# Reordering of the expert weight loads in `expert_tiles`: gate/up and down weights issued separately on the sync queue

A Trainium2 kernel in raw Bass, reviewed for correctness before it was run.

## The reference

~~~python
import numpy as np
import jax
import jax.numpy as jnp
def _softmax(x, axis=-1):
    return jax.nn.softmax(x, axis=axis)
def _gelu(x):
    return jax.nn.gelu(x, approximate=True)
def _silu(x):
    return jax.nn.silu(x)
def _sigmoid(x):
    return jax.nn.sigmoid(x)
def _layernorm(x, axis=-1, eps=1e-05):
    m = jnp.mean(x, axis=axis, keepdims=True)
    v = jnp.var(x, axis=axis, keepdims=True)
    return (x - m) / jnp.sqrt(v + eps)
def _scatter_add(tgt, idx, src, axis=0):
    return tgt.at[idx].add(src)
def _segment_sum(src, seg, n):
    return jax.ops.segment_sum(src, seg, n)
kernel_name = 'mk_xattn_ffn_d2_seqx_r4_553c8e'
def setup_inputs(seed: int=0):
    np.random.seed(seed)
    _w = jnp.asarray
    def _rec_inputs():
        import jax
        import jax.numpy as jnp
        _rk = jax.random.key(seed)
        x = -0.000125 + 0.9999 * jax.random.normal(jax.random.fold_in(_rk, 1), (4, 512, 512), jnp.float32)
        _lenS = 512 - jax.random.randint(jax.random.fold_in(_rk, 7), (4,), 0, max(1, 512 // 4) + 1, jnp.int32)
        _lenS2 = 512 - jax.random.randint(jax.random.fold_in(_rk, 8), (4,), 0, max(1, 512 // 4) + 1, jnp.int32)
        _ctx_2048P = jax.random.normal(jax.random.fold_in(_rk, 11), (4, 16, 512), jnp.float32)
        _ctx_2048c = jax.random.dirichlet(jax.random.fold_in(_rk, 511), 0.3 * jnp.ones((16,), jnp.float32), (4, 512))
        _ctx_2048t = jnp.einsum('bsk,bkd->bsd', _ctx_2048c, _ctx_2048P)
        _ctx_2048t = _ctx_2048t * jax.lax.rsqrt(jnp.mean(jnp.square(_ctx_2048t)) + 1e-12) * 0.953939
        ctx_2048 = -0.00010331 + 0.999899 * (_ctx_2048t + 0.3 * jax.random.normal(jax.random.fold_in(_rk, 611), (4, 512, 512), jnp.float32))
        _validS = jnp.arange(512)[None, :] < _lenS[:, None]
        _validS2 = jnp.arange(512)[None, :] < _lenS2[:, None]
        _causal = jnp.tril(jnp.ones((512, 512), dtype=bool))
        mask_Bx1xS2_ff0 = jnp.where(jnp.ones((4, 1, 512), dtype=bool), 0.0, -1000000000.0).astype(jnp.float32)
        return (x, ctx_2048, mask_Bx1xS2_ff0)
    x, ctx_2048, mask_Bx1xS2_ff0 = _rec_inputs()
    def _L0_xattn_setup():
        import jax, jax.numpy as jnp
        import numpy as np
        FP8_E4M3_MAX = 448.0
        EPS = 1e-12
        def _fp8_quant_dequant(x):
            amax = jnp.max(jnp.abs(x))
            scale = FP8_E4M3_MAX / jnp.maximum(amax, EPS)
            q = jnp.clip(x * scale, -FP8_E4M3_MAX, FP8_E4M3_MAX).astype(jnp.float8_e4m3fn)
            return q.astype(jnp.float32) / scale
        key = jax.random.key(seed)
        k1, k2 = jax.random.split(key)
        B, M, K, N = (32, 128, 512, 512)
        inp = jax.random.normal(k1, (B, M, K), dtype=jnp.float32)
        weight = jax.random.normal(k2, (B, K, N), dtype=jnp.float32)
        bias = jnp.zeros((B, 1, N), dtype=jnp.float32)
        return {'input': inp, 'weight': weight, 'bias': bias}
    _L0_xattn_all = _L0_xattn_setup()
    _L0_xattn_in = {k: v for k, v in _L0_xattn_all.items() if k in ()}
    del _L0_xattn_all
    def _L0_ffn_setup():
        import jax, jax.numpy as jnp
        import numpy as np
        E, K, H, I = (64, 6, 512, 352)
        NS = 2
        IS = NS * I
        CAP = 64
        T_TOKENS = (1, 256)
        SCALE = 0.02
        def _moe_infer(x, gate_w, w_gate, w_up, w_down):
            T = x.shape[0]
            TK = T * K
            logits = x @ gate_w.T
            scores = jax.nn.softmax(logits, axis=-1)
            topk_w, topk_i = jax.lax.top_k(scores, K)
            flat_i = topk_i.reshape(-1)
            flat_w = topk_w.reshape(-1)
            token_ids = jnp.arange(TK, dtype=jnp.int32) // K
            order = jnp.argsort(flat_i)
            sorted_e = flat_i[order]
            counts = jnp.bincount(flat_i, length=E)
            starts = jnp.concatenate([jnp.zeros((1,), counts.dtype), jnp.cumsum(counts)[:-1]])
            pos_sorted = jnp.arange(TK) - starts[sorted_e]
            pos = jnp.zeros((TK,), jnp.int32).at[order].set(pos_sorted.astype(jnp.int32))
            valid = pos < CAP
            slot = jnp.where(valid, pos, CAP)
            buf = jnp.zeros((E, CAP + 1, H), x.dtype).at[flat_i, slot].set(x[token_ids])
            g = jnp.einsum('ech,ehi->eci', buf, w_gate)
            u = jnp.einsum('ech,ehi->eci', buf, w_up)
            y = jnp.einsum('eci,eih->ech', jax.nn.silu(g) * u, w_down)
            out_slots = y[flat_i, slot] * (flat_w * valid)[:, None]
            return out_slots.reshape(T, K, H).sum(axis=1)
        key = jax.random.key(seed)
        ks = jax.random.split(key, 8)
        f32 = jnp.float32
        return {'hidden_states': jax.random.normal(ks[0], (*T_TOKENS, H), f32), 'gate_w': jax.random.normal(ks[1], (E, H), f32) * SCALE, 'w_gate': jax.random.normal(ks[2], (E, H, I), f32) * SCALE, 'w_up': jax.random.normal(ks[3], (E, H, I), f32) * SCALE, 'w_down': jax.random.normal(ks[4], (E, I, H), f32) * SCALE, 'sw_gate': jax.random.normal(ks[5], (H, IS), f32) * SCALE, 'sw_up': jax.random.normal(ks[6], (H, IS), f32) * SCALE, 'sw_down': jax.random.normal(ks[7], (IS, H), f32) * SCALE}
    _L0_ffn_all = _L0_ffn_setup()
    _L0_ffn_in = {k: v for k, v in _L0_ffn_all.items() if k in ('gate_w', 'w_gate', 'w_up', 'w_down', 'sw_gate', 'sw_up', 'sw_down')}
    del _L0_ffn_all
    def _L1_xattn_setup():
        import jax, jax.numpy as jnp
        import numpy as np
        B, S, DIM, HD = (4, 256, 512, 128)
        H = DIM // HD
        GN_EPS = 0.001
        def _decay_masks(n_heads, seq_len):
            gam = 1.0 - 2.0 ** (-5.0 - jnp.arange(n_heads, dtype=jnp.float32))
            idx = jnp.arange(seq_len, dtype=jnp.float32)
            expo = idx[None, :] - idx[:, None]
            D = jnp.where(expo[None, :, :] <= 0, gam[:, None, None] ** expo[None, :, :], 0.0)
            return D / jnp.sqrt(D.sum(axis=-1))[:, None, :]
        key = jax.random.key(seed)
        ks = jax.random.split(key, 8)
        x = jax.random.normal(ks[0], (B, S, DIM), dtype=jnp.float32)
        k = jax.random.normal(ks[1], (B, S, DIM), dtype=jnp.float32)
        v = jax.random.normal(ks[2], (B, S, DIM), dtype=jnp.float32)
        Wh = jax.random.normal(ks[3], (H, HD, HD), dtype=jnp.float32) / np.sqrt(HD)
        wg_w = jax.random.normal(ks[4], (DIM, DIM), dtype=jnp.float32) / np.sqrt(DIM)
        wo_w = jax.random.normal(ks[5], (DIM, DIM), dtype=jnp.float32) / np.sqrt(DIM)
        gn_gamma = jnp.ones((DIM,), dtype=jnp.float32)
        gn_beta = jnp.zeros((DIM,), dtype=jnp.float32)
        return {'x': x, 'k': k, 'v': v, 'Wh': Wh, 'wg_w': wg_w, 'wo_w': wo_w, 'gn_gamma': gn_gamma, 'gn_beta': gn_beta}
    _L1_xattn_all = _L1_xattn_setup()
    _L1_xattn_in = {k: v for k, v in _L1_xattn_all.items() if k in ('Wh', 'wg_w', 'wo_w', 'gn_gamma', 'gn_beta')}
    del _L1_xattn_all
    def _L1_ffn_setup():
        import jax, jax.numpy as jnp
        import numpy as np
        TOP_K = 4
        ROUTED_SCALE = 1.0
        NORM_TOPK = True
        B, S, H = (1, 512, 512)
        E, I = (16, 192)
        IS = 192
        key = jax.random.key(seed)
        ks = jax.random.split(key, 8)
        s = 0.02
        return {'hidden_states': jax.random.normal(ks[0], (B, S, H), jnp.float32), 'router_w': jax.random.normal(ks[1], (E, H), jnp.float32) * s, 'e_bias': jax.random.normal(ks[2], (E,), jnp.float32) * s, 'gate_up_proj': jax.random.normal(ks[3], (E, 2 * I, H), jnp.float32) * s, 'down_proj': jax.random.normal(ks[4], (E, H, I), jnp.float32) * s, 'shared_gate_w': jax.random.normal(ks[5], (IS, H), jnp.float32) * s, 'shared_up_w': jax.random.normal(ks[6], (IS, H), jnp.float32) * s, 'shared_down_w': jax.random.normal(ks[7], (H, IS), jnp.float32) * s}
    _L1_ffn_all = _L1_ffn_setup()
    _L1_ffn_in = {k: v for k, v in _L1_ffn_all.items() if k in ('router_w', 'e_bias', 'gate_up_proj', 'down_proj', 'shared_gate_w', 'shared_up_w', 'shared_down_w')}
    del _L1_ffn_all
    return {'x': x, 'ctx_2048': ctx_2048, 'mask_Bx1xS2_ff0': mask_Bx1xS2_ff0, 'L0_ffn_gate_w': _L0_ffn_in['gate_w'], 'L0_ffn_w_gate': _L0_ffn_in['w_gate'], 'L0_ffn_w_up': _L0_ffn_in['w_up'], 'L0_ffn_w_down': _L0_ffn_in['w_down'], 'L0_ffn_sw_gate': _L0_ffn_in['sw_gate'], 'L0_ffn_sw_up': _L0_ffn_in['sw_up'], 'L0_ffn_sw_down': _L0_ffn_in['sw_down'], 'L1_xattn_Wh': _L1_xattn_in['Wh'], 'L1_xattn_wg_w': _L1_xattn_in['wg_w'], 'L1_xattn_wo_w': _L1_xattn_in['wo_w'], 'L1_xattn_gn_gamma': _L1_xattn_in['gn_gamma'], 'L1_xattn_gn_beta': _L1_xattn_in['gn_beta'], 'L1_ffn_router_w': _L1_ffn_in['router_w'], 'L1_ffn_e_bias': _L1_ffn_in['e_bias'], 'L1_ffn_gate_up_proj': _L1_ffn_in['gate_up_proj'], 'L1_ffn_down_proj': _L1_ffn_in['down_proj'], 'L1_ffn_shared_gate_w': _L1_ffn_in['shared_gate_w'], 'L1_ffn_shared_up_w': _L1_ffn_in['shared_up_w'], 'L1_ffn_shared_down_w': _L1_ffn_in['shared_down_w']}
def reference(x, ctx_2048, mask_Bx1xS2_ff0, L0_ffn_gate_w, L0_ffn_w_gate, L0_ffn_w_up, L0_ffn_w_down, L0_ffn_sw_gate, L0_ffn_sw_up, L0_ffn_sw_down, L1_xattn_Wh, L1_xattn_wg_w, L1_xattn_wo_w, L1_xattn_gn_gamma, L1_xattn_gn_beta, L1_ffn_router_w, L1_ffn_e_bias, L1_ffn_gate_up_proj, L1_ffn_down_proj, L1_ffn_shared_gate_w, L1_ffn_shared_up_w, L1_ffn_shared_down_w):
    import jax
    import jax.numpy as jnp
    def _L0_xattn_ref(input, weight, bias):
        import jax, jax.numpy as jnp
        import numpy as np
        FP8_E4M3_MAX = 448.0
        EPS = 1e-12
        def _fp8_quant_dequant(x):
            amax = jnp.max(jnp.abs(x))
            scale = FP8_E4M3_MAX / jnp.maximum(amax, EPS)
            q = jnp.clip(x * scale, -FP8_E4M3_MAX, FP8_E4M3_MAX).astype(jnp.float8_e4m3fn)
            return q.astype(jnp.float32) / scale
        x_dq = _fp8_quant_dequant(input)
        w_dq = _fp8_quant_dequant(weight)
        out = jnp.einsum('bmk,bkn->bmn', x_dq, w_dq)
        out = out + bias
        return out
    def _L0_ffn_ref(hidden_states, gate_w, w_gate, w_up, w_down, sw_gate, sw_up, sw_down):
        import jax, jax.numpy as jnp
        import numpy as np
        E, K, H, I = (64, 6, 512, 352)
        NS = 2
        IS = NS * I
        CAP = 64
        T_TOKENS = (1, 256)
        SCALE = 0.02
        def _moe_infer(x, gate_w, w_gate, w_up, w_down):
            T = x.shape[0]
            TK = T * K
            logits = x @ gate_w.T
            scores = jax.nn.softmax(logits, axis=-1)
            topk_w, topk_i = jax.lax.top_k(scores, K)
            flat_i = topk_i.reshape(-1)
            flat_w = topk_w.reshape(-1)
            token_ids = jnp.arange(TK, dtype=jnp.int32) // K
            order = jnp.argsort(flat_i)
            sorted_e = flat_i[order]
            counts = jnp.bincount(flat_i, length=E)
            starts = jnp.concatenate([jnp.zeros((1,), counts.dtype), jnp.cumsum(counts)[:-1]])
            pos_sorted = jnp.arange(TK) - starts[sorted_e]
            pos = jnp.zeros((TK,), jnp.int32).at[order].set(pos_sorted.astype(jnp.int32))
            valid = pos < CAP
            slot = jnp.where(valid, pos, CAP)
            buf = jnp.zeros((E, CAP + 1, H), x.dtype).at[flat_i, slot].set(x[token_ids])
            g = jnp.einsum('ech,ehi->eci', buf, w_gate)
            u = jnp.einsum('ech,ehi->eci', buf, w_up)
            y = jnp.einsum('eci,eih->ech', jax.nn.silu(g) * u, w_down)
            out_slots = y[flat_i, slot] * (flat_w * valid)[:, None]
            return out_slots.reshape(T, K, H).sum(axis=1)
        orig_shape = hidden_states.shape
        x = hidden_states.reshape(-1, orig_shape[-1])
        y = _moe_infer(x, gate_w, w_gate, w_up, w_down).reshape(orig_shape)
        shared = jax.nn.silu(hidden_states @ sw_gate) * (hidden_states @ sw_up) @ sw_down
        return y + shared
    def _L1_xattn_ref(x, k, v, Wh, wg_w, wo_w, gn_gamma, gn_beta):
        import jax, jax.numpy as jnp
        import numpy as np
        B, S, DIM, HD = (4, 256, 512, 128)
        H = DIM // HD
        GN_EPS = 0.001
        def _decay_masks(n_heads, seq_len):
            gam = 1.0 - 2.0 ** (-5.0 - jnp.arange(n_heads, dtype=jnp.float32))
            idx = jnp.arange(seq_len, dtype=jnp.float32)
            expo = idx[None, :] - idx[:, None]
            D = jnp.where(expo[None, :, :] <= 0, gam[:, None, None] ** expo[None, :, :], 0.0)
            return D / jnp.sqrt(D.sum(axis=-1))[:, None, :]
        b, s, dim = x.shape
        h, hd, _ = Wh.shape
        xh = x.reshape(b, s, h, hd)
        kh = k.reshape(b, s, h, hd)
        vh = v.reshape(b, s, h, hd)
        Q = jnp.einsum('bshd,hde->bshe', xh, Wh)
        K = jnp.einsum('bshd,hde->bshe', kh, Wh)
        V = jnp.einsum('bshd,hde->bshe', vh, Wh)
        scores = jnp.einsum('bshe,bthe->bhst', Q, K) / jnp.sqrt(jnp.float32(hd))
        Dn = _decay_masks(h, s)
        masked = scores * Dn[None, :, :, :]
        A = jnp.maximum(jnp.abs(masked.sum(axis=0)), 1.0)
        O = jnp.einsum('hst,bthe->bshe', A, V).reshape(b, s, dim)
        mu = O.mean(axis=-1, keepdims=True)
        var = O.var(axis=-1, keepdims=True)
        Y = (O - mu) / jnp.sqrt(var + GN_EPS) * gn_gamma + gn_beta
        W = jax.nn.relu(x @ wg_w)
        return W * Y @ wo_w
    def _L1_ffn_ref(hidden_states, router_w, e_bias, gate_up_proj, down_proj, shared_gate_w, shared_up_w, shared_down_w):
        import jax, jax.numpy as jnp
        import numpy as np
        TOP_K = 4
        ROUTED_SCALE = 1.0
        NORM_TOPK = True
        B, S, H = (1, 512, 512)
        E, I = (16, 192)
        IS = 192
        orig_shape = hidden_states.shape
        x = hidden_states.reshape(-1, orig_shape[-1])
        T = x.shape[0]
        scores = jax.nn.sigmoid(x @ router_w.T)
        _, topk_idx = jax.lax.top_k(scores + e_bias[None, :], TOP_K)
        topk_w = jnp.take_along_axis(scores, topk_idx, axis=1)
        if NORM_TOPK:
            topk_w = topk_w / (topk_w.sum(axis=-1, keepdims=True) + 1e-20)
        topk_w = topk_w * ROUTED_SCALE
        combine = jnp.zeros((T, E), x.dtype).at[jnp.arange(T)[:, None], topk_idx].add(topk_w)
        def step(acc, xs):
            gu_w, d_w, c = xs
            gu = x @ gu_w.T
            g, u = jnp.split(gu, 2, axis=1)
            y = jax.nn.silu(g) * u @ d_w.T
            return (acc + c[:, None] * y, None)
        routed, _ = jax.lax.scan(step, jnp.zeros_like(x), (gate_up_proj, down_proj, combine.T))
        shared = jax.nn.silu(x @ shared_gate_w.T) * (x @ shared_up_w.T) @ shared_down_w.T
        return (routed + shared).reshape(orig_shape)
    x = x + _L0_xattn_ref(_layernorm(x, axis=-1), ctx_2048, mask_Bx1xS2_ff0)
    x = x + _L0_ffn_ref(_layernorm(x, axis=-1), L0_ffn_gate_w, L0_ffn_w_gate, L0_ffn_w_up, L0_ffn_w_down, L0_ffn_sw_gate, L0_ffn_sw_up, L0_ffn_sw_down)
    x = x + _L1_xattn_ref(_layernorm(x, axis=-1), ctx_2048, ctx_2048, L1_xattn_Wh, L1_xattn_wg_w, L1_xattn_wo_w, L1_xattn_gn_gamma, L1_xattn_gn_beta)
    x = x + _L1_ffn_ref(_layernorm(x, axis=-1), L1_ffn_router_w, L1_ffn_e_bias, L1_ffn_gate_up_proj, L1_ffn_down_proj, L1_ffn_shared_gate_w, L1_ffn_shared_up_w, L1_ffn_shared_down_w)
    return x
_drawn_inputs = setup_inputs
def setup_inputs(seed=0):
    import zlib
    import numpy as np
    out = dict(_drawn_inputs(seed))
    spreads = {'L1_xattn_gn_gamma': (1.0, 0.6), 'L1_xattn_gn_beta': (0.0, 2.0)}
    factors = {'L0_ffn_gate_w': 8.0,
     'L0_ffn_w_gate': 8.0,
     'L0_ffn_w_up': 8.0,
     'L0_ffn_w_down': 8.0,
     'L0_ffn_sw_gate': 8.0,
     'L0_ffn_sw_up': 8.0,
     'L0_ffn_sw_down': 8.0,
     'L1_ffn_router_w': 8.0,
     'L1_ffn_e_bias': 8.0,
     'L1_ffn_gate_up_proj': 8.0,
     'L1_ffn_down_proj': 8.0,
     'L1_ffn_shared_gate_w': 8.0,
     'L1_ffn_shared_up_w': 8.0,
     'L1_ffn_shared_down_w': 8.0}
    for name, (base, spread) in spreads.items():
        noise = np.random.default_rng([zlib.crc32(name.encode()), seed]).standard_normal(out[name].shape)
        drawn = base * np.exp(spread * noise) if base else spread * noise
        out[name] = jnp.asarray(drawn.astype(out[name].dtype))
    for name, factor in factors.items():
        out[name] = (out[name] * factor).astype(out[name].dtype)
    return out
~~~

## The kernel before

This version passed the check below.

Parts that the change does not touch are left out, as marked.

~~~python
import numpy as np
import concourse.bass as bass
from concourse import mybir
from contextlib import ExitStack
F32 = mybir.dt.float32
BF16 = mybir.dt.bfloat16
I32 = mybir.dt.int32
U32 = mybir.dt.uint32
ALU = mybir.AluOpType
ACT = mybir.ActivationFunctionType
AX = mybir.AxisListType
P = 128
B = 4
S = 512
D = 512
T = B * S
NT = T // P
KC = D // P
TB = S // P
LN_EPS = 1e-5
GN_EPS = 1e-3
FP8_MAX = 448.0
MIN_NORMAL = 2.0 ** -6
EXPONENT_BITS = 0x7F800000
SNAP = 1.5 * 2.0 ** 20
E0, K0, I0, CAP = 64, 6, 352, 64
E1, K1, I1 = 16, 4, 192
IS0, IS1 = 2 * I0, I1
NH, HD = 4, 128
N_TILES0 = E0 * CAP // P
N_TILES1 = T * K1 // P + E1
AHEAD = 2
SKIPPED = 1 << 20
C_ID, C_UP, C_IOTA, C_TOK, C_START = 0, 128, 256, 320, 336
C_ALL = C_START + N_TILES1
def chunks(width):
    return [(c, min(P, width - c)) for c in range(0, width, P)]
class Chain:
    def __init__(self, eng, sem):
# ... lines 40 to 44 left out
class Program:
    def __init__(self, nc, dram, ctx):
        self.nc, self.dram, self.ctx, self.sems = nc, dram, ctx, []
        self.bank = [ctx.enter_context(nc.psum_tensor(f"bank{i}", [P, 512], F32)) for i in range(8)]
# ... lines 49 to 52 left out
        self.ones = self.sb(ctx, "ones", [P, P], BF16)
        self.tile_expert = self.sb(ctx, "tile_expert", [P, N_TILES1], I32)
        self.ident = self.const[:, C_ID:C_ID + P]
    def sb(self, ctx, name, shape, dt=F32):
        return ctx.enter_context(self.nc.sbuf_tensor(name, shape, dt))
    def sem(self, name):
        self.sems.append(self.nc.alloc_semaphore(name=name))
        return self.sems[-1]
    def clear_semaphores(self):
        self.nc.clear_and_free_semaphores(self.sems)
# ... lines 63 to 70 left out
def cross_attention(pg):
    nc, x, bank = pg.nc, pg.x, pg.bank
    with ExitStack() as ctx:
        def sb(name, shape, dt=F32):
            return pg.sb(ctx, "xa_" + name, shape, dt)
        c = sb("context", [P, NT, S])
        xh = sb("normed", [P, NT, D])
# ... lines 78 to 116 left out
        bankb = [bank[i][:, :].bitcast(BF16)[:, 0:KC * P].rearrange("p (k t) -> p k t", k=KC) for i in (0, 1)]
        with nc.Block() as block:
            @block.sync
            def _(sp):
# ... lines 121 to 136 left out
            def _(pool):
# ... lines 138 to 144 left out
                pool.wait_ge(row_max, 1)
                nc.gpsimd.partition_all_reduce(amax[:], amp[:], P, bass.bass_isa.ReduceOp.max).then_inc(all_max, 1)
            @block.scalar
            def _(act):
# ... lines 149 to 158 left out
            def _(v):
# ... lines 160 to 164 left out
                for b in range(B):
# ... lines 166 to 182 left out
                    nc.vector.tensor_reduce(am[:, 0, b:b + 1], xh[:, four, :], AX.XY, ALU.max,
                                            apply_absolute_value=True)
                for b in range(B):
                    v.wait_ge(c_in[b], 16)
                    last = nc.vector.tensor_reduce(am[:, 1, b:b + 1], c[:, TB * b:TB * b + TB, :], AX.XY, ALU.max,
                                                   apply_absolute_value=True)
                link(last)
                nc.vector.tensor_reduce(amp[:], am[:], AX.X, ALU.max).then_inc(row_max, 1)
# ... lines 191 to 250 left out
def layernorm(pg, name, rows=None):
    nc, x, bank = pg.nc, pg.x, pg.bank
    with ExitStack() as ctx:
        xh = pg.sb(ctx, name + "_normed", [P, 4, D])
        stats = pg.sb(ctx, name + "_stats", [P, NT, 6])
# ... lines 256 to 266 left out
        stored = [pg.sem(f"{name}_stored{i}") for i in range(4)]
        with nc.Block() as block:
            @block.vector
            def _(v):
# ... lines 271 to 314 left out
def route_and_share(pg, layer, out=None):
    nc, x, xnT, bank, dram = pg.nc, pg.x, pg.xnT, pg.bank, pg.dram
    first = layer == 0
    E, K, W = (E0, K0, IS0) if first else (E1, K1, IS1)
    parts = chunks(W)
    NP = len(parts)
    name = f"r{layer}_"
    groups = T // 512
    slot_list = dram[f"list{layer}"]
    n_slots = (N_TILES0 if first else N_TILES1) * P
    with ExitStack() as ctx:
        def sb(n, shape, dt=F32):
            return pg.sb(ctx, name + n, shape, dt)
        router = sb("router", [P, KC, E])
        gate_up = sb("gate_up", [P, KC, 2 * W])
# ... lines 330 to 347 left out
        ends_i = sb("ends_i", [P, E], I32)
        te = sb("te", [P, N_TILES1]) if not first else None
        after = sb("after", [P, N_TILES1, E]) if not first else None
        tok = sb("tok", [P, NT, 1], I32)
        slots = sb("slots", [P, NT, K], I32)
# ... lines 353 to 356 left out
        gate_in = pg.sem(name + "gate_in")
        down_in = pg.sem(name + "down_in")
        bias_in = pg.sem(name + "bias_in")
        dve = pg.sem(name + "dve")
# ... lines 361 to 376 left out
        scattered = [pg.sem(f"{name}scattered{i}") for i in range(2)]
        with nc.Block() as block:
            @block.sync
            def _(sp):
                sp.dma_start(router[:], dram[f"router{layer}"]).then_inc(router_in, 16)
                if not first:
                    sp.dma_start(bias[:], dram["e_bias"]).then_inc(bias_in, 16)
                sp.dma_start(gate_up[:], dram[f"shared_gate_up{layer}"]).then_inc(gate_in, 16)
                for c, (o, w) in enumerate(parts):
                    sp.dma_start(down[0:w, c, :], dram[f"shared_down{layer}"][o:o + w, :]).then_inc(down_in, 16)
                if out is not None:
                    with sp.Fori(0, NT) as n:
                        sp.wait_ge(summed, n + 1)
                        sp.dma_start(out[bass.ds(n * P, P), :], x[:, n, :]).then_inc(x_stored, 16)
                    sp.wait_ge(x_stored, 16 * NT)
            @block.tensor
            def _(pe):
# ... lines 394 to 401 left out
                pe.wait_ge(gate_in, 16)
                pe.wait_ge(down_in, 16 * NP)
                def group(g):
                    for c, (o, w) in enumerate(parts):
# ... lines 406 to 409 left out
                        for half in range(2):
                            for k in range(KC):
                                last = nc.tensor.matmul(bank[2 * (c % 2) + half][0:w, :],
                                                        gate_up[:, k, half * W + o:half * W + o + w],
                                                        xnT[:, k, bass.ds(g * 512, 512)],
                                                        start=(k == 0), stop=(k == KC - 1))
                        last.then_inc(gated, 1)
# ... lines 417 to 425 left out
                pe.wait_ge(masks_ready, 1)
                for h in range(NT // per_bank if E == E0 else 1):
                    tiles = slice(h * per_bank, min(NT, (h + 1) * per_bank))
                    cols = (tiles.stop - tiles.start) * E
                    nc.tensor.matmul(bank[6 + h][:, 0:cols], pg.up[:], mask[:, tiles, :], start=True, stop=False)
                    last = nc.tensor.matmul(bank[6 + h][:, 0:cols], pg.ones[:], before[:, tiles, :],
                                            start=False, stop=True)
                if not first:
                    last = nc.tensor.matmul(bank[7][:, 0:E], pg.ones[:], before[:, NT, :], start=True, stop=True)
                last.then_inc(pos_ready, 1)
                with pe.Fori(1, groups) as g:
                    group(g)
            @block.scalar
            def _(act):
                def silus(g):
                    for c, (o, w) in enumerate(parts):
# ... lines 442 to 444 left out
                        nc.scalar.activation(silu[0:w, c % 2, :], bank[2 * (c % 2)][0:w, :], ACT.Silu).then_inc(silued, 1)
                if not first:
                    act.wait_ge(logits_copied, 1)
                    nc.scalar.activation(logits[:], logits[:], ACT.Sigmoid).then_inc(sig_ready, 1)
                silus(0)
                if first:
                    act.wait_ge(shifted, 1)
                    nc.scalar.activation(value[:], value[:], ACT.Exp)
                    nc.scalar.activation(top[:], top[:], ACT.Exp).then_inc(exp_ready, 1)
                with act.Fori(1, groups) as g:
                    silus(g)
            @block.vector
            def _(v):
# ... lines 458 to 472 left out
                if E == E0:
# ... lines 474 to 477 left out
                    ranked = logits
                else:
                    nc.vector.tensor_copy(logits[:], bank[6][:, 0:NT * E].rearrange("p (n e) -> p n e", e=E)
                                          ).then_inc(logits_copied, 1)
# ... lines 482 to 494 left out
                add(0)
                if first:
                    greatest = top[:, :, 0:1]
                    link(nc.vector.tensor_tensor(value[:], logits[:], greatest.to_broadcast([P, NT, E]), ALU.subtract))
# ... lines 499 to 508 left out
                for n in range(NT):
                    last = nc.vector.tensor_reduce(work[:, 0, 0, :] if False else pos[:, n, :],
                                                   chosen[:, n].rearrange("p k e -> p e k"), AX.X, ALU.add)
                link(last)
                link(nc.vector.tensor_copy(mask[:], pos[:]))
                for n in range(NT):
                    link(nc.vector.tensor_tensor(before[:, n + 1, :], before[:, n, :], mask[:, n, :], ALU.add))
                nc.vector.tensor_copy(total[:, 0:1], total[:, 0:1] if first else at[:, 0, 0:1]).then_inc(masks_ready, 1)
                v.wait_ge(pos_ready, 1)
                if first:
                    for h in range(2):
                        last = nc.vector.tensor_copy(pos[:, h * per_bank:(h + 1) * per_bank, :],
                                                     bank[6 + h][:].rearrange("p (n e) -> p n e", e=E))
                    link(last)
                else:
                    link(nc.vector.tensor_scalar(ends[:, 0, :], bank[7][:, 0:E], float(P - 1), None, ALU.add))
                    link(nc.vector.tensor_copy(ends_i[:], ends[:, 0, :]))
# ... lines 526 to 538 left out
                    link(nc.vector.tensor_scalar(te[:], te[:], float(E - 1), None, ALU.min))
                    link(nc.vector.tensor_copy(pg.tile_expert[:], te[:]))
                    nc.vector.memset(ends[:, 1 - cur, 0:1], 0.0)
                    link(nc.vector.tensor_copy(ends[:, 1 - cur, 1:E], ends[:, cur, 0:E - 1]))
# ... lines 543 to 551 left out
                link(last)
                if first:
                    link(nc.vector.tensor_scalar(kept[:], slot[:], float(CAP), None, ALU.is_lt))
                    link(nc.vector.tensor_scalar(slots[:], top_at[:, :, 0:K].bitcast(I32), 1, None,
# ... lines 556 to 570 left out
                    link(nc.vector.tensor_reduce(total[:], value[:], AX.X, ALU.add))
                else:
                    link(nc.vector.tensor_copy(slots[:], slot[:]))
                    link(nc.vector.tensor_scalar(slots[:], slots[:], P - 1, None, ALU.bitwise_and))
# ... lines 575 to 579 left out
                                                        op0=ALU.mult, op1=ALU.add))
                    for n in range(NT):
                        link(nc.vector.tensor_tensor(work[:, n % 4], chosen[:, n],
                                                     logits[:, n, :].unsqueeze(1).to_broadcast([P, K, E]), ALU.mult))
                        last = nc.vector.tensor_reduce(top[:, n, 0:K], work[:, n % 4], AX.X, ALU.add)
                    link(last)
                    link(nc.vector.tensor_reduce(total[:], top[:, :, 0:K], AX.X, ALU.add))
                    link(nc.vector.tensor_scalar(total[:], total[:], 1e-20, None, ALU.add))
                link(nc.vector.tensor_copy(slots[:], slot[:]))
                link(nc.vector.reciprocal(total[:], total[:]))
                link(nc.vector.tensor_copy(tok[:, :, 0], pg.const[:, C_TOK:C_TOK + NT]))
                nc.vector.tensor_tensor(share[:], top[:, :, 0:K],
                                        total[:].unsqueeze(2).to_broadcast([P, NT, K]), ALU.mult).then_inc(slots_ready, 1)
                with v.Fori(1, groups) as g:
                    for c in range(NP):
                        multiply(g, c)
                    add(g)
            @block.gpsimd
            def _(pool):
                pool.wait_ge(slots_ready, 1)
                def scatter(n, i, wait):
                    if wait is not None:
                        pool.wait_ge(scattered[i], wait)
                    nc.gpsimd.tensor_copy(entry_now[:, i, :, 0], tok[:, n, :].to_broadcast([P, K]))
                    nc.gpsimd.tensor_copy(entry_now[:, i, :, 1].bitcast(F32), share[:, n, :])
                    nc.gpsimd.tensor_copy(slot_now[:, i, :], slots[:, n, :]).then_inc(now_ready, 1)
                    pool.wait_ge(now_ready, n + 1)
                    pool.sem_inc(waited, 1)
                    for k in range(K):
                        nc.gpsimd.indirect_dma_start(
                            out=slot_list, out_offset=bass.IndirectOffsetOnAxis(ap=slot_now[:, i, k:k + 1], axis=0),
                            in_=entry_now[:, i, k, :], in_offset=None, bounds_check=n_slots - 1,
                            oob_is_err=False).then_inc(scattered[i], 16)
                scatter(0, 0, None)
                scatter(1, 1, None)
                with pool.Fori(1, NT // 2) as q:
                    scatter(2 * q, 0, q * (16 * K))
                    scatter(2 * q + 1, 1, q * (16 * K))
                pool.wait_ge(scattered[0], 16 * K * NT // 2)
                pool.wait_ge(scattered[1], 16 * K * NT // 2)
def expert_tiles(pg, layer, totals):
    nc, bank, dram = pg.nc, pg.bank, pg.dram
    first = layer == 0
    n_tiles, n_exp, W = (N_TILES0, 2, I0) if first else (N_TILES1, 1, I1)
    M = P // n_exp
    parts = chunks(W) if first else [(0, W // 2), (W // 2, W // 2)]
    NP = len(parts)
    piece = parts[0][1]
    full = W // piece
    rest = W - full * piece
    name = f"e{layer}_"
    slot_list = dram[f"list{layer}"]
    with ExitStack() as ctx:
        def sb(n, shape, dt=F32):
            return pg.sb(ctx, name + n, shape, dt)
        gate_up = sb("gate_up", [P, 2, n_exp, KC, 2 * W])
        down = sb("down", [piece, 2, n_exp, full, D])
        down_rest = sb("down_rest", [rest, 2, n_exp, D]) if rest else None
        entries = sb("entries", [P, n_tiles, 2], I32)
        second = sb("second", [M, n_tiles, 2], I32) if n_exp == 2 else None
        ids = [sb(f"ids{i}", [P, 1], I32) for i in range(2)]
        targets = [sb(f"targets{i}", [M, n_exp], I32) for i in range(2)]
        rows = [sb(f"rows{i}", [P, D]) for i in range(2)]
        xT = sb("xT", [P, 2, KC, P])
        silu = sb("silu", [P, 2, W])
        h = sb("h", [P, 2, W])
        hT = sb("hT", [P, NP, P])
        y = [sb(f"y{i}", [P, D]) for i in range(2)]
        gu_in = [[pg.sem(f"{name}gu_in{i}_{e}") for e in range(n_exp)] for i in range(2)]
        down_in = [pg.sem(f"{name}down_in{i}") for i in range(2)]
        entries_in = pg.sem(name + "entries_in")
        ids_ready = pg.sem(name + "ids_ready")
        targets_ready = pg.sem(name + "targets_ready")
        rows_in = [pg.sem(f"{name}rows_in{i}") for i in range(2)]
        cleared = pg.sem(name + "cleared")
        added = [pg.sem(f"{name}added{e}") for e in range(n_exp)]
        sums_done = pg.sem(name + "sums_done")
        row_turned = pg.sem(name + "row_turned")
        xT_ready = pg.sem(name + "xT_ready")
        gated = pg.sem(name + "gated")
        silued = pg.sem(name + "silued")
        h_ready = pg.sem(name + "h_ready")
        h_turned = pg.sem(name + "h_turned")
        hT_ready = pg.sem(name + "hT_ready")
        downed = pg.sem(name + "downed")
        y_ready = pg.sem(name + "y_ready")
        waited = pg.sem(name + "waited")
        merged = 2 * W <= 512
        downs = 2 if rest else 1
        def done(j):
            return j + 1 + AHEAD
        def g_ps(i):
            return bank[i][:, 0:W]
        def u_ps(i):
            return bank[i][:, W:2 * W] if merged else bank[2 + i][:, 0:W]
        with nc.Block() as block:
            @block.sync
            def _(sp):
                def hold():
                    sp.sem_inc(waited, 1)
                def load(j, i, again):
                    w = j if first else sp.value_load(pg.tile_expert[0:1, bass.ds(j, 1)], min_val=0, max_val=E1 - 1)
                    if again:
                        sp.wait_ge(gated, done(j) - 2)
                        hold()
                    for e in range(n_exp):
                        if again:
                            if e:
                                sp.wait_ge(down_in[1 - i], (j - 1 - (1 - i)) * 8 * downs + 16 * downs)
                            else:
                                sp.wait_ge(gu_in[1 - i][n_exp - 1], (j - 1 - (1 - i)) * 8 + 16)
                            hold()
                        sp.dma_start(gate_up[:, i, e], dram[f"gate_up{layer}"][w, :, e]).then_inc(gu_in[i][e], 16)
                    if again:
                        sp.wait_ge(downed, done(j) - 2)
                        hold()
                        if n_exp > 1:
                            sp.wait_ge(gu_in[i][0], (j - i) * 8 + 16)
                            hold()
                    sp.dma_start(down[:, i], dram[f"down{layer}"][w]).then_inc(down_in[i], 16)
                    if rest:
                        sp.dma_start(down_rest[:, i], dram[f"down_rest{layer}"][w]).then_inc(down_in[i], 16)
                lines = slot_list.rearrange("(p t) c -> p t c", p=P)
                sp.dma_start(entries[:], lines).then_inc(entries_in, 16)
                if n_exp == 2:
                    sp.dma_start(second[:], lines[M:P]).then_inc(entries_in, 16)
                load(0, 0, False)
                load(1, 1, False)
                with sp.Fori(1, n_tiles // 2) as q:
                    load(2 * q, 0, True)
                    load(2 * q + 1, 1, True)
            @block.gpsimd
            def _(pool):
                def gather(j, i, again=True):
                    if again:
                        pool.wait_ge(rows_in[i], (j - i) * 8)
                    nc.gpsimd.tensor_copy(ids[i][:], entries[:, j, 0:1]).then_inc(ids_ready, 1)
                    pool.wait_ge(row_turned, done(j) - 2)
                    pool.wait_ge(ids_ready, j + 1)
                    pool.sem_inc(waited, 1)
                    nc.gpsimd.indirect_dma_start(
                        out=rows[i][:], out_offset=None, in_=dram["rows"],
                        in_offset=bass.IndirectOffsetOnAxis(ap=ids[i][:, 0:1], axis=0),
                        bounds_check=T - 1, oob_is_err=False).then_inc(rows_in[i], 16)
                def add(j, i):
                    if not (isinstance(j, int) and j == 0):
                        for e in range(n_exp):
                            pool.wait_ge(added[e], 16 * j)
                    pool.sem_inc(sums_done, 1)
                    nc.gpsimd.tensor_copy(targets[i][:, 0:1], entries[0:M, j, 0:1]).then_inc(targets_ready, 1)
                    if n_exp == 2:
                        nc.gpsimd.tensor_copy(targets[i][:, 1:2], second[:, j, 0:1]).then_inc(targets_ready, 1)
                    pool.wait_ge(targets_ready, (j + 1) * n_exp)
                    pool.wait_ge(y_ready, done(j))
                    pool.sem_inc(waited, 1)
                    for e in range(n_exp):
                        nc.gpsimd.indirect_dma_start(
                            out=totals[e], out_offset=bass.IndirectOffsetOnAxis(ap=targets[i][:, e:e + 1], axis=0),
                            in_=y[i][e * M:(e + 1) * M, :], in_offset=None, bounds_check=T - 1, oob_is_err=False,
                            compute_op=ALU.add).then_inc(added[e], 16)
                for i in range(2):
                    nc.gpsimd.memset(rows[i][:], 0.0).then_inc(cleared, 1)
                pool.wait_ge(cleared, 2)
                pool.sem_inc(sums_done, 1)
                pool.wait_ge(entries_in, 16 * n_exp)
                gather(0, 0, False)
                gather(1, 1, False)
                gather(2, 0)
                gather(3, 1)
                add(0, 0)
                gather(4, 0)
                add(1, 1)
                gather(5, 1)
                with pool.Fori(1, n_tiles // 2 - 2) as q:
                    add(2 * q, 0)
                    gather(2 * q + 4, 0)
                    add(2 * q + 1, 1)
                    gather(2 * q + 5, 1)
                for j in range(n_tiles - 4, n_tiles):
                    add(j, j % 2)
                for e in range(n_exp):
                    pool.wait_ge(added[e], 16 * n_tiles)
            @block.tensor
            def _(pe):
                def turn_rows(j, i):
                    pe.wait_ge(rows_in[i], (j - i) * 8 + 16)
                    pe.wait_ge(xT_ready, done(j) - 1)
                    for k in range(KC):
                        last = nc.tensor.transpose(bank[4][:, k * P:(k + 1) * P], rows[i][:, k * P:(k + 1) * P], pg.ident)
                    last.then_inc(row_turned, 1)
                def gate(j, i):
                    for e in range(n_exp):
                        pe.wait_ge(gu_in[i][e], (j - i) * 8 + 16)
                    pe.wait_ge(xT_ready, done(j))
                    pe.wait_ge(h_ready, done(j) - 2)
                    for k in range(KC):
                        for e in range(n_exp):
                            r = slice(e * M, (e + 1) * M)
                            if merged:
                                last = nc.tensor.matmul(bank[i][r, 0:2 * W], xT[:, i, k, r], gate_up[:, i, e, k, :],
                                                        start=(k == 0), stop=(k == KC - 1))
                            else:
                                nc.tensor.matmul(bank[i][r, 0:W], xT[:, i, k, r], gate_up[:, i, e, k, 0:W],
                                                 start=(k == 0), stop=(k == KC - 1))
                    if not merged:
                        for k in range(KC):
                            for e in range(n_exp):
                                r = slice(e * M, (e + 1) * M)
                                last = nc.tensor.matmul(bank[2 + i][r, 0:W], xT[:, i, k, r],
                                                        gate_up[:, i, e, k, W:2 * W],
                                                        start=(k == 0), stop=(k == KC - 1))
                    last.then_inc(gated, 1)
                def turn_h(j, i):
                    pe.wait_ge(h_ready, done(j))
                    pe.wait_ge(hT_ready, done(j) - 1)
                    for c, (o, w) in enumerate(parts):
                        last = nc.tensor.transpose(bank[5][0:w, c * P:(c + 1) * P], h[:, i, o:o + w], pg.ident)
                    last.then_inc(h_turned, 1)
                def go_down(j, i):
                    pe.wait_ge(hT_ready, done(j))
                    pe.wait_ge(down_in[i], (j - i) * 8 * downs + 16 * downs)
                    pe.wait_ge(y_ready, done(j) - 2)
                    for c, (o, w) in enumerate(parts):
                        for e in range(n_exp):
                            r = slice(e * M, (e + 1) * M)
                            rhs = down[:, i, e, c, :] if c < full else down_rest[:, i, e, :]
                            last = nc.tensor.matmul(bank[6 + i][r, :], hT[0:w, c, r], rhs,
                                                    start=(c == 0), stop=(c == NP - 1))
                    last.then_inc(downed, 1)
                def step(j, i):
                    turn_h(j - 1, 1 - i)
# ... lines 811 to 817 left out
                turn_rows(1, 1)
                with pe.Fori(0, n_tiles // 2 - 1) as q:
                    step(2 * q + 1, 1)
                    step(2 * q + 2, 0)
                gate(n_tiles - 1, 1)
                turn_h(n_tiles - 2, 0)
                go_down(n_tiles - 2, 0)
                turn_h(n_tiles - 1, 1)
                go_down(n_tiles - 1, 1)
            @block.scalar
            def _(act):
# ... lines 829 to 846 left out
                copy_xT(1, 1)
                with act.Fori(0, n_tiles // 2 - 1) as q:
                    silus(2 * q + 1, 1)
                    copy_xT(2 * q + 2, 0)
# ... lines 851 to 853 left out
                    store(2 * q + 1, 1)
                silus(n_tiles - 1, 1)
                store(n_tiles - 2, 0)
                store(n_tiles - 1, 1)
            @block.vector
            def _(v):
# ... lines 860 to 871 left out
                multiply(0, 0)
                with v.Fori(0, n_tiles // 2 - 1) as q:
                    copy_hT(2 * q)
                    multiply(2 * q + 1, 1)
                    copy_hT(2 * q + 1)
                    multiply(2 * q + 2, 0)
                copy_hT(n_tiles - 2)
                multiply(n_tiles - 1, 1)
                copy_hT(n_tiles - 1)
def add_routed(pg):
    nc, x = pg.nc, pg.x
    with ExitStack() as ctx:
        y = pg.sb(ctx, "routed_rows", [P, NT, D])
        fetched = [pg.sem(f"routed_fetched{b}") for b in range(B)]
        with nc.Block() as block:
            @block.sync
            def _(sp):
# ... lines 889 to 898 left out
def retention(pg):
    nc, x, xnT, bank, dram = pg.nc, pg.x, pg.xnT, pg.bank, pg.dram
    with ExitStack() as outer:
        o = pg.sb(outer, "rt_o", [P, NT, D])
        with ExitStack() as ctx:
            retention_heads(pg, ctx, o)
        with ExitStack() as ctx:
            retention_out(pg, ctx, o)
def retention_heads(pg, ctx, o):
    nc, xnT, bank, dram = pg.nc, pg.xnT, pg.bank, pg.dram
    def sb(n, shape, dt=F32):
        return pg.sb(ctx, "rt_" + n, shape, dt)
    wh = [sb(f"wh{i}", [P, HD]) for i in range(2)]
    cT = [sb(f"cT{i}", [P, T]) for i in range(2)]
# ... lines 913 to 926 left out
    ones_ready = pg.sem("rt_ones_ready")
    with nc.Block() as block:
        @block.sync
        def _(sp):
            def load(h, i, again):
                if again:
                    sp.wait_ge(projected, (h - 1) * 12)
                    sp.wait_ge(weighed, (h - 1) * TB)
                sp.dma_start(wh[i][:], dram["wh"][h]).then_inc(head_in[i], 16)
                sp.dma_start(cT[i][:], dram["contextT"][h]).then_inc(head_in[i], 16)
                sp.dma_start(decay[i][:], dram["decay"][h]).then_inc(head_in[i], 16)
            load(0, 0, False)
            load(1, 1, False)
            for h in range(2, NH):
                load(h, h % 2, True)
        @block.gpsimd
        def _(pool):
            nc.gpsimd.memset(aT[:], 1.0).then_inc(ones_ready, 1)
        @block.tensor
        def _(pe):
            def head(h, i):
                pe.wait_ge(head_in[i], (h - i) * 24 + 48)
                for r in range(12):
                    pe.wait_ge(drained, h * 12 + r + 1)
                    b = r % 4
                    if r < 4:
                        last = nc.tensor.matmul(bank[b][:], wh[i][:], xnT[:, h, b * S:(b + 1) * S],
                                                start=True, stop=True)
                    elif r < 8:
                        last = nc.tensor.matmul(bank[b][:], wh[i][:], cT[i][:, b * S:(b + 1) * S],
                                                start=True, stop=True)
                    else:
                        for bb in range(B):
                            t0 = bb * S + b * P
                            last = nc.tensor.matmul(bank[b][:, bb * HD:(bb + 1) * HD], cT[i][:, t0:t0 + P], wh[i][:],
                                                    start=True, stop=True)
                    last.then_inc(projected, 1)
                pe.wait_ge(drained, h * 12 + 12 + 4)
# ... lines 965 to 971 left out
                for j in range(TB):
# ... lines 973 to 976 left out
                    last.then_inc(mixed, 1)
            with pe.Fori(0, NH // 2) as q:
                head(2 * q, 0)
                head(2 * q + 1, 1)
        @block.scalar
        def _(act):
            act.sem_inc(drained, 4)
            act.sem_inc(o_ready, 2)
            o_view = o[:].rearrange("p (b j) d -> p b j d", b=B)
            with act.Fori(0, NH) as h:
                for r in range(12):
                    act.wait_ge(projected, h * 12 + r + 1)
                    b = r % 4
                    dst = qT[:, b * S:(b + 1) * S] if r < 4 else kT[:, b * S:(b + 1) * S] if r < 8 else vals[:, b, :]
                    nc.scalar.copy(dst, bank[b][:]).then_inc(drained, 1)
                for t in range(TB):
                    act.wait_ge(decayed, h * TB + t + 3)
                    nc.scalar.activation(aT[:, t, t * P:S], aT[:, t, t * P:S], ACT.Abs).then_inc(made_positive, 1)
                for j in range(TB):
                    act.wait_ge(mixed, h * TB + j + 1)
                    nc.scalar.copy(o_view[:, :, j, bass.ds(h * HD, HD)],
                                   bank[6 + j % 2][:].rearrange("p (b e) -> p b e", b=B)).then_inc(o_ready, 1)
        @block.vector
        def _(v):
            v.sem_inc(decayed, 2)
            v.wait_ge(ones_ready, 1)
            def head(h, i):
                for t in range(TB):
# ... lines 1005 to 1009 left out
                    nc.vector.tensor_scalar(aT[:, t, cols], aT[:, t, cols], 1.0, None, ALU.max).then_inc(weighed, 1)
            with v.Fori(0, NH // 2) as q:
                head(2 * q, 0)
                head(2 * q + 1, 1)
def retention_out(pg, ctx, o):
    nc, x, xnT, bank, dram = pg.nc, pg.x, pg.xnT, pg.bank, pg.dram
    def sb(n, shape, dt=F32):
        return pg.sb(ctx, "ro_" + n, shape, dt)
    wg = sb("wg", [P, KC, D])
    wo = sb("wo", [P, KC, D])
# ... lines 1020 to 1040 left out
    added = pg.sem("ro_added")
    with nc.Block() as block:
        @block.sync
        def _(sp):
# ... lines 1045 to 1128 left out
def store_x(pg, out):
    nc = pg.nc
    done = pg.sem("out_done")
    with nc.Block() as block:
        @block.sync
        def _(sp):
# ... lines 1135 to 1137 left out
STAGES = 4
def build(nc, dram, out):
    with ExitStack() as ctx:
        pg = Program(nc, dram, ctx)
        cross_attention(pg)
# ... lines 1143 to 1151 left out
        if STAGES > 3:
            layernorm(pg, "ln2", rows=dram["rows"])
            route_and_share(pg, 1, out)
            expert_tiles(pg, 1, [out])
        else:
            store_x(pg, out)
def decay_table():
# ... lines 1159 to 1162 left out
    d = d / np.sqrt(d.sum(axis=-1, dtype=np.float32))[:, None, :] / np.sqrt(np.float32(HD))
    return np.ascontiguousarray(d.transpose(0, 2, 1).reshape(NH, TB, P, S).transpose(0, 2, 1, 3)).astype(np.float32)
def constants():
    c = np.zeros((P, C_ALL), np.float32)
# ... lines 1167 to 1170 left out
    c[:, C_START:C_START + N_TILES1] = np.arange(N_TILES1) * P
    return c
def rows_first(w):
    *lead, k, n = w.shape
    return np.ascontiguousarray(np.swapaxes(w.reshape(*lead, k // P, P, n), -3, -2))
def kernel(**inputs):
    import concourse.bacc as bacc
# ... lines 1178 to 1184 left out
    arrays = {
# ... lines 1186 to 1191 left out
        "router1": rows_first(a["L1_ffn_router_w"].T),
        "e_bias": np.broadcast_to(a["L1_ffn_e_bias"].reshape(1, E1), (P, E1)),
        "shared_gate_up0": rows_first(np.concatenate([a["L0_ffn_sw_gate"], a["L0_ffn_sw_up"]], axis=1)),
        "shared_down0": a["L0_ffn_sw_down"],
# ... lines 1196 to 1199 left out
        "down_rest0": down0[:, full0:].reshape(E0 // 2, 2, I0 - full0, D).transpose(0, 2, 1, 3),
        "gate_up1": rows_first(a["L1_ffn_gate_up_proj"].transpose(0, 2, 1)).reshape(E1, P, 1, KC, 2 * I1),
        "down1": down1.reshape(E1, 2, I1 // 2, D).transpose(0, 2, 1, 3).reshape(E1, I1 // 2, 1, 2, D),
        "wh": a["L1_xattn_Wh"],
        "wg": rows_first(a["L1_xattn_wg_w"]),
# ... lines 1205 to 1208 left out
    }
    nc = bacc.Bacc("TRN2", target_bir_lowering=False, num_devices=1)
    dram, sent = {}, {}
    for name, v in arrays.items():
        v = np.ascontiguousarray(v)
        sent[f"in_{name}"] = v
        dram[name] = nc.dram_tensor(f"in_{name}", v.shape, mybir.dt.from_np(v.dtype), kind="ExternalInput").ap()
    dram["rows"] = nc.dram_tensor("rows", (T, D), F32).ap()
    for layer, tiles in ((0, N_TILES0), (1, N_TILES1)):
        dram[f"list{layer}"] = nc.dram_tensor(f"list{layer}", (tiles * P, 2), I32).ap()
    for e in range(2):
        dram[f"total0_{e}"] = nc.dram_tensor(f"total0_{e}", (T, D), F32).ap()
    out = nc.dram_tensor("out", (T, D), F32, kind="ExternalOutput").ap()
    build(nc, dram, out)
    r = run_bass_kernel_spmd(nc, [sent], core_ids=[0])
    return np.asarray(r.results[0]["out"]).reshape(B, S, D)
~~~

## The change

The change splits the per-tile weight load of the expert stage into `load_gate_up` and `load_down`, so that the gate/up weights of tile j+1 are requested before the down weights of tile j. The gate/up buffer is free once the gate matmuls of tile j-1 are done. The down buffer frees later, so the sync queue no longer delays the next gate/up transfer behind a wait for `downed`. The waits that chain one large transfer after another are rewritten to follow the new order, with a prologue for tiles 0 to 2 and a tail for the last tiles.

~~~diff
--- before.py
+++ after.py
@@ -676,39 +676,51 @@
             @block.sync
             def _(sp):
                 def hold():
                     sp.sem_inc(waited, 1)
-                def load(j, i, again):
-                    w = j if first else sp.value_load(pg.tile_expert[0:1, bass.ds(j, 1)], min_val=0, max_val=E1 - 1)
+                def expert(j):
+                    return j if first else sp.value_load(pg.tile_expert[0:1, bass.ds(j, 1)], min_val=0, max_val=E1 - 1)
+                def load_gate_up(j, i, again):
+                    w = expert(j)
                     if again:
                         sp.wait_ge(gated, done(j) - 2)
                         hold()
                     for e in range(n_exp):
                         if again:
                             if e:
-                                sp.wait_ge(down_in[1 - i], (j - 1 - (1 - i)) * 8 * downs + 16 * downs)
+                                sp.wait_ge(down_in[i], (j - 2 - i) * 8 * downs + 16 * downs)
                             else:
                                 sp.wait_ge(gu_in[1 - i][n_exp - 1], (j - 1 - (1 - i)) * 8 + 16)
                             hold()
                         sp.dma_start(gate_up[:, i, e], dram[f"gate_up{layer}"][w, :, e]).then_inc(gu_in[i][e], 16)
+                def load_down(j, i, again):
+                    w = expert(j)
                     if again:
                         sp.wait_ge(downed, done(j) - 2)
                         hold()
                         if n_exp > 1:
-                            sp.wait_ge(gu_in[i][0], (j - i) * 8 + 16)
+                            sp.wait_ge(gu_in[1 - i][0], (j + 1 - (1 - i)) * 8 + 16)
                             hold()
                     sp.dma_start(down[:, i], dram[f"down{layer}"][w]).then_inc(down_in[i], 16)
                     if rest:
                         sp.dma_start(down_rest[:, i], dram[f"down_rest{layer}"][w]).then_inc(down_in[i], 16)
                 lines = slot_list.rearrange("(p t) c -> p t c", p=P)
                 sp.dma_start(entries[:], lines).then_inc(entries_in, 16)
                 if n_exp == 2:
                     sp.dma_start(second[:], lines[M:P]).then_inc(entries_in, 16)
-                load(0, 0, False)
-                load(1, 1, False)
-                with sp.Fori(1, n_tiles // 2) as q:
-                    load(2 * q, 0, True)
-                    load(2 * q + 1, 1, True)
+                load_gate_up(0, 0, False)
+                load_down(0, 0, False)
+                load_gate_up(1, 1, False)
+                load_down(1, 1, False)
+                load_gate_up(2, 0, True)
+                with sp.Fori(1, n_tiles // 2 - 1) as q:
+                    load_gate_up(2 * q + 1, 1, True)
+                    load_down(2 * q, 0, True)
+                    load_gate_up(2 * q + 2, 0, True)
+                    load_down(2 * q + 1, 1, True)
+                load_gate_up(n_tiles - 1, 1, True)
+                load_down(n_tiles - 2, 0, True)
+                load_down(n_tiles - 1, 1, True)
             @block.gpsimd
             def _(pool):
                 def gather(j, i, again=True):
                     if again:
~~~

## The check

The check is the build for the chip, then a run in the instruction-level simulator with its race detector on. The run must end, and the outputs must be finite and agree with the reference within bounds. The ways it can end:

A. it passes
B. a data race: two accesses to the same memory (SBUF, PSUM or DRAM) that nothing orders, a PSUM bank conflict among them
C. a semaphore race: a wait that different increments can meet, or an increment or clear that is not ordered with a wait and can change what the wait sees
D. deadlock or hang: instructions wait on each other for ever, whether the build finds the cycle, the simulator stops, or the run times out
E. NaN or inf turns up in an output or on the way
F. wrong values: finite, but they differ from the reference by more than the check allows
G. a read of memory that was never written or still holds another tile's data, or an access out of bounds
H. the build refuses the kernel: no space, an operand or instruction that the hardware rules do not allow, or a check of the builder such as low-precision accumulation
I. the chip stops the program with an error

## The review, before the run

**Issue order.** The sync queue now runs gu0 d0 gu1 d1 gu2, then gu(2q+1) d(2q) gu(2q+2) d(2q+1) per trip, then gu(n-1) d(n-2) d(n-1). For layer 0, `N_TILES0` = 64·64/128 = 32, so q runs 1 to 14. The loop covers gu3..gu30 and d2..d29, and the tail covers gu31, d30 and d31. Every tile is loaded exactly once. Layer 1 has 80 tiles, also even, so the same pattern covers it.

**Buffer reuse.** `gate_up[:, i]` is overwritten only after `sp.wait_ge(gated, done(j) - 2)`, which means gate(j-2) is done. `down` and `down_rest` are overwritten only after `sp.wait_ge(downed, done(j) - 2)`. Both guards are unchanged and still sit in front of their DMAs. Safe.

**Semaphore reuse.** The next increments of `gu_in[i][e]` and `down_in[i]` are issued only after PE has passed its wait for tile j-2, through `gated` and `downed`. The sync queue's own waits are in program order. No wait can be met by a later tile's partial count.

**Wait in `load_gate_up`, e=1.** `down_in[i]` must reach (j-2-i)·8·2 + 32 in layer 0.
- gu2 waits for 32 on `down_in[0]`, which is d0.
- gu3 waits for 32 on `down_in[1]`, which is d1.
- gu4 waits for 64 on `down_in[0]`, which is d2, issued just before it.
- gu31 waits for (31-2-1)·16+32 = 480 on `down_in[1]`, which is d1..d29, fifteen tiles of 32.

All of these can be met.

**Wait in `load_gate_up`, e=0.** It names tile j-1 on the other parity, which is always issued earlier. Safe.

**Wait in `load_down` when `n_exp > 1`.** `gu_in[1 - i][0]` must reach (j+1-(1-i))·8+16, the count for tile **j+1**.
- d2 needs 32 on `gu_in[1][0]`, met by gu3.
- d3 needs 48 on `gu_in[0][0]`, met by gu4.
- d29 needs (30-0)·8+16 = 256 on `gu_in[0][0]`, met by gu30.
- d30 needs (31-1)·8+16 = 256 on `gu_in[1][0]`, met by gu31.
- d31 (`load_down(n_tiles - 1, 1, True)`) needs (32-0)·8+16 = **272** on `gu_in[0][0]`.

Even tiles 0..30 make sixteen DMAs of 16 each, 256 in total. Tile 32 does not exist and nothing else increments that semaphore. The last call still passes `again=True`, and layer 0 has `n_exp` = 2, so the wait is emitted and can never be met.

**Consequence.** SP stops before d31. PE's `go_down(31, 1)` waits for `down_in[1]` ≥ (31-1)·16+32 = 512, while only 480 arrive. `downed` and `y_ready` then miss their last step, so gpsimd's `add(31, 1)` waits for ever and the block cannot end. This happens in the first call of `expert_tiles`, so layer 1 is never reached. Layer 1 alone would escape, because it has `n_exp` = 1 and skips this wait.

**Steady-state cycle.** gu(j+1) needs gate(j-1), whose weights and any earlier `go_down` inputs were issued before it. d(j) needs `go_down(j-2)`, whose inputs are also already issued. No cycle exists before the tail.

**Build.** There are more `value_load` calls in layer 1, but each value is short-lived. Tensor shapes, SBUF space and PSUM use are unchanged. Numerics are unchanged, because the same bytes go to the same buffers.

Least trusted: the tail call `load_down(n_tiles - 1, 1, True)` together with `sp.wait_ge(gu_in[1 - i][0], (j + 1 - (1 - i)) * 8 + 16)`.

A 3%, B 1%, C 2%, D 91%, E 0%, F 1%, G 0%, H 2%, I 0%.

Forecast: D.

## The result

The version deadlocked.

~~~text
DeadlockException: Deadlock detected!
simulate(): machine quiescent with 5 timeline(s) still parked — deadlock:
  core 0 I-1911: parked on SemWait { wait: SyncWait { sync_type: semaphore, id: 157, ant_name: Some("e0_gu_in0_0"), wait_mode: sem_ge_imm, wait_value: Some(272), wait_reg: None }, receive_overhead_ns: 0 }
  core 0 I-2143: parked on SemWait { wait: SyncWait { sync_type: semaphore, id: 180, ant_name: Some("e0_y_ready"), wait_mode: sem_ge_imm, wait_value: Some(34), wait_reg: None }, receive_overhead_ns: 8 }
  core 0 I-2342: parked on SemWait { wait: SyncWait { sync_type: semaphore, id: 162, ant_name: Some("e0_down_in1"), wait_mode: sem_ge_imm, wait_value: Some(512), wait_reg: None }, receive_overhead_ns: 12 }
  core 0 I-2425: parked on SemWait { wait: SyncWait { sync_type: semaphore, id: 179, ant_name: Some("e0_downed"), wait_mode: sem_ge_imm, wait_value: Some(34), wait_reg: None }, receive_overhead_ns: 4 }
  core 0 I-2488: parked on SemWait { wait: SyncWait { sync_type: semaphore, id: 97, ant_name: Some("barrier_Pool_Activation_PE_DVE_SP_release"), wait_mode: sem_ge_imm, wait_value: Some(1), wait_reg: None }, receive_overhead_ns: 11 }
  The program has branches, so an instruction said to be still to come may never run.
  Core 0: SP is stuck at I-1911 (EventSemaphore, just before kernel.py:703): e0_gu_in0_0 (Sem157) is 256 and must be >= 272. Everything found on this core that adds to it has run; SP I-1862 (DMACopy, kernel.py:694) is the last in program order.
  Core 0: DVE is stuck at I-2488 (EventSemaphore, just before kernel.py:910): barrier_Pool_Activation_PE_DVE_SP_release (Sem97) is 0 and must be >= 1. PL I-2493 (EventSemaphore) would add 4, but comes 9 instructions after I-2143, where PL is stuck; 8 more instructions would add to it.
  Core 0: ACT is stuck at I-2425 (EventSemaphore, just before kernel.py:852): e0_downed (Sem179) is 33 and must be >= 34. PE I-2348 (Matmult, kernel.py:818) would add 1, but comes 6 instructions after I-2342, where PE is stuck.
  Core 0: PL is stuck at I-2143 (EventSemaphore, just before kernel.py:748): e0_y_ready (Sem180) is 33 and must be >= 34. ACT I-2426 (Activation, kernel.py:852) would add 1, but comes 1 instruction after I-2425, where ACT is stuck.
  Core 0: PE is stuck at I-2342 (EventSemaphore, just before kernel.py:818): e0_down_in1 (Sem162) is 480 and must be >= 512. SP I-1912 (DMACopy, kernel.py:703) would add 16, but comes 1 instruction after I-1911, where SP is stuck; 1 more instruction would add to it.
~~~

## The repair

A later version passed the same check. Against the failing version:

~~~diff
--- before.py
+++ after.py
@@ -691,19 +691,19 @@
                             else:
                                 sp.wait_ge(gu_in[1 - i][n_exp - 1], (j - 1 - (1 - i)) * 8 + 16)
                             hold()
                         sp.dma_start(gate_up[:, i, e], dram[f"gate_up{layer}"][w, :, e]).then_inc(gu_in[i][e], 16)
                 def load_down(j, i, again):
                     w = expert(j)
                     if again:
                         sp.wait_ge(downed, done(j) - 2)
                         hold()
-                        if n_exp > 1:
+                        if n_exp > 1 and not (isinstance(j, int) and j == n_tiles - 1):
                             sp.wait_ge(gu_in[1 - i][0], (j + 1 - (1 - i)) * 8 + 16)
                             hold()
                     sp.dma_start(down[:, i], dram[f"down{layer}"][w]).then_inc(down_in[i], 16)
                     if rest:
                         sp.dma_start(down_rest[:, i], dram[f"down_rest{layer}"][w]).then_inc(down_in[i], 16)
                 lines = slot_list.rearrange("(p t) c -> p t c", p=P)
                 sp.dma_start(entries[:], lines).then_inc(entries_in, 16)
                 if n_exp == 2:
                     sp.dma_start(second[:], lines[M:P]).then_inc(entries_in, 16)
~~~

## Why

**The lines.** The fault lies in how two lines meet. In `load_down` the author's change rewrote the pacing wait to `sp.wait_ge(gu_in[1 - i][0], (j + 1 - (1 - i)) * 8 + 16)`, which asks for the gate/up load of tile j+1. The tail still ends with `load_down(n_tiles - 1, 1, True)`, so the last call asks for a tile past the end. The old wait, on `gu_in[i][0]` with `(j - i) * 8 + 16`, named tile j itself, which always exists.

**The arithmetic.** In layer 0 `N_TILES0` is 64·64/128 = 32, so the last call has j = 31 and i = 1. It waits on `gu_in[0][0]` for (31 + 1 - 0)·8 + 16 = 272. Only even tiles add to that semaphore: tile 0, tile 2, and `load_gate_up(2 * q + 2, 0, True)` for q = 1 to 14, which gives tiles 4 to 30. That is 16 loads of 16, or 256. The tool prints the same numbers: `e0_gu_in0_0 (Sem157) is 256 and must be >= 272`, and says everything it found that adds to the semaphore has run.

**What parks behind it.** This is not a ring. SP waits for an increment the program does not contain, and the other engines wait downstream of SP.
- SP stops at I-1911. Its next instruction, I-1912, is the down DMA that would add to `e0_down_in1`.
- PE stops at I-2342 with `e0_down_in1` at 480. `go_down(31, 1)` needs (31 - 1)·16 + 32 = 512, and the fifteen odd tiles 1 to 29 have given 15·32 = 480.
- ACT stops at I-2425 with `e0_downed` at 33 against 34. The missing step is PE I-2348, which comes after PE's wait.
- Pool stops at I-2143 with `e0_y_ready` at 33 against `done(31)` = 34. The missing step is ACT I-2426, which comes after ACT's wait.
- DVE waits at a barrier whose release comes after Pool's wait.

**The repair.** The condition becomes `if n_exp > 1 and not (isinstance(j, int) and j == n_tiles - 1):`. Inside `sp.Fori` the tile number passed to `load_down` is a loop value that in layer 0 runs no further than 29, and the `isinstance` test keeps those waits. `load_down(n_tiles - 2, 0, True)` passes 30 and keeps its wait for tile 31, which is met: (31 - 1)·8 + 16 = 256, from sixteen odd tiles. Only the wait of the last call is dropped, together with the `hold()` under it.

This cures the fault. The dropped wait only spaced one transfer behind another. The guard on the buffer, `sp.wait_ge(downed, done(j) - 2)`, remains in front of the DMA, and the later version passed the same check, race detector included. The repair changes no other line.

**What is not at fault.** The rewritten wait in `load_gate_up`, the prologue and the loop order are the same in the failing and the passing version. Layer 1 has `n_exp` = 1, so it never emits the faulty wait.

**Not settled.** No timing is shown, so whether the new order is faster is open. Passing a flag from the tail call instead of testing j should do the same; that is not run.

## On a chip

Yes, a chip would hang too: SP would wait for a semaphore value that no instruction produces. This rests on the counts in the code and on the Trainium skill's page "Debugging Trainium Hangs", which lists unsatisfiable semaphore waits among the causes of kernel hangs; no chip run is shown.

## The review in hindsight

The review was right in letter, place and numbers. What decided it was evaluating the rewritten wait at the first and last tiles of each parity instead of at a generic j: "d31 (`load_down(n_tiles - 1, 1, True)`) needs (32-0)·8+16 = **272** on `gu_in[0][0]`", set against the 256 that the sixteen even loads can give. It also predicted PE at 512 against 480 and Pool behind it, and both appear in the tool's report.

Two links were left implicit. It did not name ACT, which stands between `downed` and `y_ready`, or DVE at the closing barrier. Its statement "No cycle exists before the tail" was argued briefly, and part of the PE order it relies on is in lines left out above. The run bears it out, since `e0_down_in1` and `e0_downed` had each advanced to one tile short of the end.

## What to carry to other kernels

When loads are reordered and a wait inside a per-tile helper is moved to the next tile's count, evaluate that wait in the last call as well as in the loop. Add up every increment its semaphore can receive and compare the sum with the largest value waited for; a target one load above the total hangs the program, however correct the steady trips are. Separate waits that protect a buffer from waits that only pace transfers: here the pacing wait could be dropped on the last tile, because the wait on `downed` still protects the data.
